# Level-2 odd-column sums moved to GpSimd through a padded level-1 buffer, with one slot's stores split into smaller DMAs

A Trainium2 kernel in raw Bass, reviewed for correctness before it was run.

## The reference

~~~python
import numpy as np
import jax
import jax.numpy as jnp
def _softmax(x, axis=-1):
    return jax.nn.softmax(x, axis=axis)
def _gelu(x):
    return jax.nn.gelu(x, approximate=True)
def _silu(x):
    return jax.nn.silu(x)
def _sigmoid(x):
    return jax.nn.sigmoid(x)
def _layernorm(x, axis=-1, eps=1e-5):
    m = jnp.mean(x, axis=axis, keepdims=True)
    v = jnp.var(x, axis=axis, keepdims=True)
    return (x - m) / jnp.sqrt(v + eps)
def _scatter_add(tgt, idx, src, axis=0):
    return tgt.at[idx].add(src)
def _segment_sum(src, seg, n):
    return jax.ops.segment_sum(src, seg, n)
kernel_name = 'mk_conv_preact_d1_conv_nchw32_7370de'
def setup_inputs(seed: int = 0):
    np.random.seed(seed)
    _w = jnp.asarray
    def _rec_inputs():
        import jax
        import jax.numpy as jnp
        _gk = jax.random.key(seed)
        x = 1.508e-05 + 1 * jax.random.normal(jax.random.fold_in(_gk, 1), (8, 32, 512, 512), jnp.float32)
        return x
    x = _rec_inputs()
    def _L0_conv_setup():
        import jax, jax.numpy as jnp
        import numpy as np
        LEVELS = 3
        def _wavelet_pyramid(x, levels=LEVELS):
            B, C, H, W = x.shape
            k1 = jnp.array([0.25, 0.5, 0.25], dtype=x.dtype)
            K = jnp.outer(k1, k1)[None, None]
            result = x
            for level in range(levels):
                sh, sw = (H // 2 ** level, W // 2 ** level)
                if min(sh, sw) <= 2:
                    break
                temp = result[:, :, :sh, :sw].reshape(B * C, 1, sh, sw)
                approx = jax.lax.conv_general_dilated(temp, K, window_strides=(1, 1), padding='SAME', dimension_numbers=('NCHW', 'OIHW', 'NCHW'))
                down = approx[:, :, ::2, ::2][:, :, :sh // 2, :sw // 2]
                result = result.at[:, :, :sh // 2, :sw // 2].set(down.reshape(B, C, sh // 2, sw // 2))
            return result
        key = jax.random.key(seed)
        x = jax.random.normal(key, (8, 32, 512, 512), dtype=jnp.float32)
        return {'x': x}
    _L0_conv_all = _L0_conv_setup()
    _L0_conv_in = {k: v for k, v in _L0_conv_all.items() if k in ()}
    del _L0_conv_all
    return {
        "x": x,
    }
def reference(x):
    import jax
    import jax.numpy as jnp
    def _L0_conv_ref(x):
        import jax, jax.numpy as jnp
        import numpy as np
        LEVELS = 3
        def _wavelet_pyramid(x, levels=LEVELS):
            B, C, H, W = x.shape
            k1 = jnp.array([0.25, 0.5, 0.25], dtype=x.dtype)
            K = jnp.outer(k1, k1)[None, None]
            result = x
            for level in range(levels):
                sh, sw = (H // 2 ** level, W // 2 ** level)
                if min(sh, sw) <= 2:
                    break
                temp = result[:, :, :sh, :sw].reshape(B * C, 1, sh, sw)
                approx = jax.lax.conv_general_dilated(temp, K, window_strides=(1, 1), padding='SAME', dimension_numbers=('NCHW', 'OIHW', 'NCHW'))
                down = approx[:, :, ::2, ::2][:, :, :sh // 2, :sw // 2]
                result = result.at[:, :, :sh // 2, :sw // 2].set(down.reshape(B, C, sh // 2, sw // 2))
            return result
        return _wavelet_pyramid(x, LEVELS)
    def _gn(v, G=16, eps=1e-5):
        B_, C_, H_, W_ = v.shape
        g = v.reshape(B_, G, C_ // G, H_, W_)
        m = jnp.mean(g, axis=(2, 3, 4), keepdims=True)
        s = jnp.var(g, axis=(2, 3, 4), keepdims=True)
        return ((g - m) / jnp.sqrt(s + eps)).reshape(v.shape)
    def _ln_c(v, eps=1e-6):
        m = jnp.mean(v, axis=1, keepdims=True)
        s = jnp.var(v, axis=1, keepdims=True)
        return (v - m) / jnp.sqrt(s + eps)
    def _ln_t(v, eps=1e-5):
        m = jnp.mean(v, axis=-1, keepdims=True)
        s = jnp.var(v, axis=-1, keepdims=True)
        return (v - m) / jnp.sqrt(s + eps)
    def _to_tokens(v):
        B_, C_, H_, W_ = v.shape
        return v.reshape(B_, C_, H_ * W_).transpose(0, 2, 1)
    def _from_tokens(t, like):
        B_, C_, H_, W_ = like.shape
        return t.transpose(0, 2, 1).reshape(B_, C_, H_, W_)
    x = x + _L0_conv_ref(_gn(x))
    return x
_drawn_inputs = setup_inputs
def setup_inputs(seed=0):
    import zlib
    import numpy as np
    out = dict(_drawn_inputs(seed))
    spreads = {}
    factors = {}
    for name, (base, spread) in spreads.items():
        noise = np.random.default_rng([zlib.crc32(name.encode()), seed]).standard_normal(out[name].shape)
        drawn = base * np.exp(spread * noise) if base else spread * noise
        out[name] = jnp.asarray(drawn.astype(out[name].dtype))
    for name, factor in factors.items():
        out[name] = (out[name] * factor).astype(out[name].dtype)
    return out
~~~

## The kernel before

This version passed the check below.

~~~python
from contextlib import ExitStack
import concourse.bass as bass
from concourse import mybir
F32 = mybir.dt.float32
BF16 = mybir.dt.bfloat16
ALU = mybir.AluOpType
ACT = mybir.ActivationFunctionType
P = 128
HP = P // 2
EPS = 1e-5
CG = 2
HALVES = 2
RPP = 2
QUAD = CG * RPP
SLOTS = 8
LAG = 1
LAG_L3 = 2
def pyramid_kernel(nc: bass.Bass, x: bass.AP, out: bass.AP):
    B, C, H, W = x.shape
    G = B * C // CG
    N = CG * H * W
    ROWS = CG * HALVES * RPP
    TOP = CG * RPP
    W1, W2, W3 = W // 2, W // 4, W // 8
    assert H == HALVES * RPP * P and G % SLOTS == 0 and G > SLOTS and CG * W1 <= 512
    def halves_of(a):
        f = a.rearrange("b (g c) (f r) w -> f (b g) c r w", c=CG, f=HALVES)
        top = f[0].rearrange("(l k) c (p s) w -> l k p c (s w)", k=SLOTS, s=RPP)
        bottom = f[1].rearrange("(l k) c (q s) w -> l k q c (s w)", k=SLOTS, s=QUAD)
        return top, bottom
    x_half, out_half = halves_of(x), halves_of(out)
    with ExitStack() as ctx:
        def sb(name, shape, dt=F32):
            return ctx.enter_context(nc.sbuf_tensor(name, shape, dt))
        def psum(name, shape):
            return ctx.enter_context(nc.psum_tensor(name, shape, F32))
        def sem(name):
            return ctx.enter_context(nc.semaphore(name))
        xs = sb("xs", [P, SLOTS, ROWS * W])
        h1 = sb("h1", [P, 2, ROWS, W1])
        a1 = sb("a1", [P, 2, HALVES, CG, W1])
        l1 = sb("l1", [P, 2, CG, RPP, W1])
        l2 = sb("l2", [P, 2, CG, W2])
        squares = sb("squares", [P, ROWS * W], BF16)
        hsum = sb("hsum", [P, 2])
        sides = sb("sides", [P, 2, ROWS])
        junk8 = sb("junk8", [P, ROWS])
        negm = sb("negm", [P, 2])
        negm_e = sb("negm_e", [P, 2])
        col_fix = sb("col_fix", [P, 2, TOP])
        sumsq = sb("sumsq", [P, 2])
        std = sb("std", [P, 2])
        ve = sb("ve", [P, 2])
        r0 = sb("r0", [P, 2])
        newt = sb("newt", [P, 2, 4])
        r = sb("r", [P, 2])
        r_plus1 = sb("r_plus1", [P, 2])
        negmr = sb("negmr", [P, 2])
        w1_prev, w1_even, w1_odd = (sb(n, [P, P]) for n in ("w1_prev", "w1_even", "w1_odd"))
        w1_above = sb("w1_above", [P, P])
        w2_first, w2_second = sb("w2_first", [P, P]), sb("w2_second", [P, P])
        w2_first2, w2_second2 = sb("w2_first2", [P, P]), sb("w2_second2", [P, P])
        w3_odd, w3_even, w3_keep = sb("w3_odd", [P, P]), sb("w3_even", [P, P]), sb("w3_keep", [P, P])
        mean_w, var_w = sb("mean_w", [P, P]), sb("var_w", [P, P])
        edge = sb("edge", [P, 1])
        one, three, half_t = sb("one", [P, 1]), sb("three", [P, 1]), sb("half_t", [P, 1])
        col_t = sb("col_t", [P, TOP])
        eps_t = sb("eps_t", [P, 1])
        l1_ps = [psum(f"l1_ps{i}", [P, RPP, CG, W1]) for i in range(2)]
        l2_ps = [psum(f"l2_ps{i}", [P, 512]) for i in range(2)]
        mean_ps = psum("mean_ps", [P, 512])
        var_ps = psum("var_ps", [P, 512])
        x_loaded = [sem(f"x_loaded{i}") for i in range(SLOTS)]
        x_stored = [sem(f"x_stored{i}") for i in range(SLOTS)]
        consts_ready = sem("consts_ready")
        const_step = sem("const_step")
        h1_part = sem("h1_part")
        sides_ready = sem("sides_ready")
        h1_ready = sem("h1_ready")
        a1_ready = sem("a1_ready")
        mean_ready = sem("mean_ready")
        negm_ready = sem("negm_ready")
        negm_e_ready = sem("negm_e_ready")
        sumsq_ready = sem("sumsq_ready")
        var_ready = sem("var_ready")
        std_ready = sem("std_ready")
        r0_ready = sem("r0_ready")
        newt_step = sem("newt_step")
        r_ready = sem("r_ready")
        coef_ready = sem("coef_ready")
        l1_ps_ready = sem("l1_ps_ready")
        l1_ready = sem("l1_ready")
        l1_fixed = sem("l1_fixed")
        scaled = sem("scaled")
        l1_added = sem("l1_added")
        l2_ps_ready = sem("l2_ps_ready")
        l2_ready = sem("l2_ready")
        l3_ps_ready = sem("l3_ps_ready")
        l2_added = sem("l2_added")
        block = ctx.enter_context(nc.Block())
        LAPS = G // SLOTS
        HEAD = [(0, u) for u in range(SLOTS)]
        TAIL = [(LAPS, u) for u in range(LAG_L3)]
        def exists(base, k):
            return not isinstance(base, int) or 0 <= base + k < G
        def later(base, k, n):
            return not isinstance(base, int) or base + k >= n
        def rows(slot):
            return xs[:, slot, :].rearrange("p (r w) -> p r w", w=W)
        def top_of(slot):
            return xs[:, slot, 0:TOP * W].rearrange("p (c s w) -> p c s w", c=CG, s=RPP)
        def bottom_of(slot):
            return xs[:, slot, TOP * W:]
        def half_of(slot, f):
            if f == 0:
                return xs[:, slot, 0:TOP * W].rearrange("p (c n) -> p c n", c=CG)
            return bottom_of(slot)
        @block.sync
        def _(sp):
            def load(lap, slot):
                if later(lap, 0, 1):
                    sp.wait_ge(x_stored[slot], 16 * HALVES * lap)
                for f in range(HALVES):
                    sp.dma_start(half_of(slot, f), x_half[f][lap, slot]).then_inc(x_loaded[slot], 16)
            for lap in range(LAPS):
                for slot in range(SLOTS):
                    load(lap, slot)
            for slot in range(SLOTS):
                sp.wait_ge(x_stored[slot], 16 * HALVES * LAPS)
        @block.gpsimd
        def _(pool):
            count = [0]
            def ordered(ins):
                count[0] += 1
                ins.then_inc(const_step, 1)
                pool.wait_ge(const_step, count[0])
            def place(view, base, pattern, fill, p_step=1):
                ordered(nc.gpsimd.affine_select(out=view, in_=view, compare_op=ALU.not_equal, fill=fill,
                                                base=base, pattern=pattern, channel_multiplier=p_step))
            def halves(w):
                return w[:].rearrange("p (s q) -> p s q", s=2)
            for w in (w1_prev, w1_even, w1_odd, w1_above, w2_first, w2_second, w3_odd, w3_keep):
                nc.gpsimd.memset(w[:], 0.0)
            nc.gpsimd.memset(mean_w[:], -0.5 / N)
            nc.gpsimd.memset(var_w[:], 1.0 / N)
            nc.gpsimd.memset(col_t[:], -0.25)
            nc.gpsimd.memset(edge[:], 1.0)
            nc.gpsimd.memset(one[:], 1.0)
            nc.gpsimd.memset(three[:], 3.0)
            nc.gpsimd.memset(half_t[:], 0.5)
            ordered(nc.gpsimd.memset(eps_t[:], EPS))
            half = P // 2
            place(w1_prev[:], 1, [[-2, P]], 1 / 16)
            place(w1_even[:], 0, [[-2, P]], 1 / 16)
            place(w1_odd[:], -1, [[-2, P]], 1 / 16)
            place(w1_above[:], 2, [[-2, P]], 1 / 16)
            place(halves(w2_first), 0, [[-1, 2], [-2, half]], 2 / 16)
            place(halves(w2_second), 0, [[-1, 2], [-2, half]], 1 / 16)
            place(halves(w2_second), 1, [[-1, 2], [-2, half]], 1 / 16)
            ordered(nc.gpsimd.tensor_scalar(w2_first2[:], w2_first[:], 2.0, 0.0, ALU.mult, ALU.add))
            ordered(nc.gpsimd.tensor_scalar(w2_second2[:], w2_second[:], 2.0, 0.0, ALU.mult, ALU.add))
            third = halves(w3_odd)[:, :, 0:half // 2]
            place(third, 0, [[-1, 2], [-2, half // 2]], 2 / 16)
            place(third, -half, [[-1, 2], [-2, half // 2]], 1 / 16)
            place(third, 1 - half, [[-1, 2], [-2, half // 2]], 1 / 16)
            place(w3_odd[:, 0:1], 1 - half, [[0, 1]], 0.0)
            place(halves(w3_keep)[:, :, half // 2:half], -half // 2, [[-half, 2], [-1, half // 2]], 1.0)
            ordered(nc.gpsimd.tensor_scalar(w3_even[:], w3_odd[:], 2.0, 0.0, ALU.mult, ALU.add))
            place(edge[:], 0, [[0, 1]], 0.75)
            top_row = col_t[:].rearrange("p (c s) -> p c s", c=CG)[:, :, 0]
            ordered(nc.gpsimd.tensor_tensor(top_row, top_row, edge[:].to_broadcast([P, CG]), ALU.mult))
            nc.gpsimd.memset(junk8[:], 0.0).then_inc(consts_ready, 1)
            def coefs(base, k):
                b = k % 2
                c = slice(b, b + 1)
                n = base + k
                pool.wait_ge(r0_ready, n + 1)
                if later(base, k, 2):
                    pool.wait_ge(scaled, n - 1)
                    pool.wait_ge(l1_added, n - 1)
                    pool.wait_ge(l2_added, n - 1)
                nc.gpsimd.tensor_tensor(newt[:, b, 0:1], r0[:, c], r0[:, c], ALU.mult).then_inc(newt_step, 1)
                nc.gpsimd.tensor_tensor(newt[:, b, 3:4], r0[:, c], half_t[:], ALU.mult)
                pool.wait_ge(newt_step, 3 * n + 1)
                nc.gpsimd.tensor_tensor(newt[:, b, 1:2], newt[:, b, 0:1], ve[:, c], ALU.mult).then_inc(newt_step, 1)
                pool.wait_ge(newt_step, 3 * n + 2)
                nc.gpsimd.tensor_tensor(newt[:, b, 2:3], three[:], newt[:, b, 1:2],
                                        ALU.subtract).then_inc(newt_step, 1)
                pool.wait_ge(newt_step, 3 * n + 3)
                nc.gpsimd.tensor_tensor(r[:, c], newt[:, b, 2:3], newt[:, b, 3:4], ALU.mult).then_inc(r_ready, 1)
                pool.wait_ge(r_ready, n + 1)
                nc.gpsimd.tensor_tensor(r_plus1[:, c], r[:, c], one[:], ALU.add)
                nc.gpsimd.tensor_tensor(negmr[:, c], negm[:, c], r[:, c], ALU.mult).then_inc(coef_ready, 1)
            def step(lap, u):
                base = lap * SLOTS
                k = u - LAG
                if exists(base, k):
                    coefs(base, k)
                if exists(base, u):
                    b = u % 2
                    c = slice(b, b + 1)
                    n = base + u
                    pool.wait_ge(negm_ready, n + 1)
                    if later(base, u, 2):
                        pool.wait_ge(l1_ready, n - 1)
                        pool.wait_ge(l1_fixed, n - 1)
                    nc.gpsimd.tensor_tensor(negm_e[:, c], negm[:, c], edge[:], ALU.mult)
                    nc.gpsimd.tensor_tensor(col_fix[:, b], negm[:, c].to_broadcast([P, TOP]), col_t[:],
                                            ALU.mult).then_inc(negm_e_ready, 1)
                    pool.wait_ge(negm_e_ready, n + 1)
                    pool.wait_ge(l1_ready, n + 1)
                    col = l1[:, b].rearrange("p c s w -> p (c s) w")[:, :, 0]
                    nc.gpsimd.tensor_tensor(col, col, col_fix[:, b], ALU.add).then_inc(l1_fixed, 1)
            for lap, u in HEAD:
                step(lap, u)
            with pool.Fori(1, LAPS) as lap:
                for u in range(SLOTS):
                    step(lap, u)
            for lap, u in TAIL:
                step(lap, u)
        @block.vector
        def _(dve):
            def rstd(base, k):
                d = slice(k % 2, k % 2 + 1)
                dve.wait_ge(std_ready, base + k + 1)
                if later(base, k, 2):
                    dve.wait_ge(coef_ready, base + k - 1)
                nc.vector.reciprocal(r0[:, d], std[:, d])
                nc.vector.tensor_scalar(ve[:, d], var_ps[:, d], EPS, None, ALU.add).then_inc(r0_ready, 1)
            def add_level1(base, k):
                b = k % 2
                d = slice(b, b + 1)
                top, l1v = top_of(k % SLOTS), l1[:, b]
                dve.wait_ge(r_ready, base + k + 1)
                dve.wait_ge(l1_fixed, base + k + 1)
                for s in range(RPP):
                    right = top[:, :, s, W2:W1]
                    nc.vector.scalar_tensor_tensor(right, l1v[:, :, s, W2:W1], r[:, d], right, ALU.mult, ALU.add)
                for s in range(RPP):
                    below = top[HP:P, :, s, 0:W2]
                    last = nc.vector.scalar_tensor_tensor(below, l1v[HP:P, :, s, 0:W2], r[HP:P, d], below, ALU.mult,
                                                          ALU.add)
                last.then_inc(l1_added, 1)
            def add_corner(base, k):
                b = k % 2
                d = slice(b, b + 1)
                img = top_of(k % SLOTS)
                dve.wait_ge(l3_ps_ready, base + k + 1)
                for s in range(RPP):
                    level = l2_ps[b][HP * s:HP * (s + 1), 0:CG * W2].rearrange("p (c w) -> p c w", c=CG)
                    corner = img[0:HP, :, s, 0:W2]
                    last = nc.vector.scalar_tensor_tensor(corner, level, r[0:HP, d], corner, ALU.mult, ALU.add)
                last.then_inc(l2_added, 1)
            def step(lap, u):
                base = lap * SLOTS
                b = u % 2
                k = u - LAG
                make = exists(base, u)
                if make:
                    dve.wait_ge(x_loaded[u], 16 * HALVES * (lap + 1))
                    if later(base, u, 2):
                        dve.wait_ge(l1_ps_ready, base + u - 1)
                    v = rows(u)
                    nc.vector.scalar_tensor_tensor(h1[:, b], v[:, :, 0:W:2], 2.0, v[:, :, 1:W:2], ALU.mult,
                                                   ALU.add).then_inc(h1_part, 1)
                if exists(base, k):
                    rstd(base, k)
                if make:
                    dve.wait_ge(h1_part, base + u + 1)
                    nc.vector.tensor_tensor(sides[:, b], h1[:, b, :, 0], v[:, :, W - 1], ALU.add).then_inc(sides_ready, 1)
                    nc.vector.scalar_tensor_tensor(h1[:, b, :, 1:W1], v[:, :, 1:W - 2:2], 1.0, h1[:, b, :, 1:W1],
                                                   ALU.mult, ALU.add,
                                                   accum_out=hsum[:, b:b + 1]).then_inc(h1_ready, 1)
                    dve.wait_ge(h1_ready, base + u + 1)
                    hp = h1[:, b].rearrange("p (i s) w -> p i s w", s=RPP)
                    av = a1[:, b].rearrange("p f c w -> p (f c) w")
                    nc.vector.scalar_tensor_tensor(av, hp[:, :, 0], 2.0, hp[:, :, 1], ALU.mult,
                                                   ALU.add).then_inc(a1_ready, 1)
                if exists(base, u - LAG_L3):
                    add_corner(base, u - LAG_L3)
                if exists(base, k):
                    add_level1(base, k)
            for lap, u in HEAD:
                step(lap, u)
            with dve.Fori(1, LAPS) as lap:
                for u in range(SLOTS):
                    step(lap, u)
            rstd(G, -1)
            add_level1(G, -1)
            add_corner(G, -2)
            add_corner(G, -1)
        @block.tensor
        def _(pe):
            pe.wait_ge(consts_ready, 1)
            def mean(base, u):
                b = u % 2
                pe.wait_ge(sides_ready, base + u + 1)
                if later(base, u, 1):
                    pe.wait_ge(negm_ready, base + u)
                dst = mean_ps[:, 0:ROWS]
                nc.tensor.matmul(dst, mean_w[:], sides[:, b], start=True, stop=False)
                pe.wait_ge(h1_ready, base + u + 1)
                nc.tensor.matmul(mean_ps[:, 0:1], mean_w[:], hsum[:, b:b + 1], start=False,
                                 stop=True).then_inc(mean_ready, 1)
            def level1(base, u):
                b = u % 2
                even, odd = l1_ps[b][:, 0], l1_ps[b][:, 1]
                second = h1[:, b, 0:TOP].rearrange("p (c s) w -> p c s w", s=RPP)[:, :, 1]
                quad, twice = h1[:, b, TOP:ROWS], {0: a1[:, b, 1, 0], 2: a1[:, b, 1, 1]}
                here = (w1_even[:, 0:HP], w1_odd[:, 0:HP])
                above = (w1_above[:, 0:HP], w1_prev[:, 0:HP])
                mid, nxt = w1_even[:, 0:HP], w1_odd[:, 0:HP]
                def top(dst, w, src, c, **flags):
                    return nc.tensor.matmul(dst[0:HP, c], w, src[:, c], **flags)
                def bottom(dst, w, src, c, **flags):
                    return nc.tensor.matmul(dst[HP:P, c], w[c], src, **flags)
                if later(base, u, 2):
                    pe.wait_ge(l1_ready, base + u - 1)
                nc.tensor.matmul(even, w1_prev[:], second, start=True, stop=False)
                for c in range(CG):
                    top(odd, mid, second, c, start=c == 0, stop=False)
                    bottom(odd, here, quad[:, 1], c, start=c == 0, stop=False)
                for c in range(CG):
                    bottom(even, above, quad[:, 3], c, start=False, stop=False)
                pe.wait_ge(a1_ready, base + u + 1)
                a_top = a1[:, b, 0]
                for c in range(CG):
                    top(even, mid, a_top, c, start=False, stop=c == 1)
                    bottom(even, here, twice[0], c, start=False, stop=c == 1)
                top(odd, nxt, a_top, 0, start=False, stop=False)
                bottom(odd, here, twice[2], 0, start=False, stop=False)
                variance(base, u)
                top(odd, nxt, a_top, 1, start=False, stop=True)
                bottom(odd, here, twice[2], 1, start=False, stop=True).then_inc(l1_ps_ready, 1)
            def variance(base, u):
                b = u % 2
                pe.wait_ge(sumsq_ready, base + u + 1)
                if later(base, u, 1):
                    pe.wait_ge(r0_ready, base + u)
                nc.tensor.matmul(var_ps[:, b:b + 1], var_w[:], sumsq[:, b:b + 1], start=True,
                                 stop=True).then_inc(var_ready, 1)
            def level2(base, u):
                b = u % 2
                pe.wait_ge(l1_fixed, base + u + 1)
                if later(base, u, 2):
                    pe.wait_ge(l2_added, base + u - 1)
                dst = l2_ps[b][:, 0:CG * W2].rearrange("p (c w) -> p c w", c=CG)
                src = l1[:, b]
                for s, (plain, twice) in enumerate(((w2_first, w2_first2), (w2_second, w2_second2))):
                    nc.tensor.matmul(dst, twice[:], src[:, :, s, 0:W1:2], start=s == 0, stop=False)
                    nc.tensor.matmul(dst, plain[:], src[:, :, s, 1:W1:2], start=False, stop=False)
                    last = nc.tensor.matmul(dst[:, :, 1:W2], plain[:], src[:, :, s, 1:W1 - 2:2], start=False,
                                            stop=s == 1)
                last.then_inc(l2_ps_ready, 1)
            def level3(base, k):
                pe.wait_ge(l2_ready, base + k + 1)
                src = l2[:, k % 2]
                dst = l2_ps[k % 2][:, 0:CG * W2].rearrange("p (c w) -> p c w", c=CG)
                nc.tensor.matmul(dst[:, :, 0:W3], w3_even[:], src[:, :, 0:W2:2], start=True, stop=False)
                nc.tensor.matmul(dst[:, :, 0:W3], w3_odd[:], src[:, :, 1:W2:2], start=False, stop=False)
                nc.tensor.matmul(dst[:, :, 1:W3], w3_odd[:], src[:, :, 1:W2 - 2:2], start=False, stop=False)
                nc.tensor.matmul(dst[:, :, 0:W3], w3_keep[:], src[:, :, 0:W3], start=False,
                                 stop=True).then_inc(l3_ps_ready, 1)
            def step(base, u):
                if exists(base, u):
                    mean(base, u)
                if exists(base, u - LAG_L3):
                    level3(base, u - LAG_L3)
                if exists(base, u):
                    level1(base, u)
                if exists(base, u - LAG):
                    level2(base, u - LAG)
            for u in range(2):
                step(0, u)
            with pe.Fori(1, G // 2) as pair:
                for u in range(2):
                    step(2 * pair, u)
            level2(G, -1)
            level3(G, -2)
            level3(G, -1)
        @block.scalar
        def _(act):
            act.wait_ge(consts_ready, 1)
            def moments(base, u):
                b = u % 2
                act.wait_ge(mean_ready, base + u + 1)
                if later(base, u, 2):
                    act.wait_ge(coef_ready, base + u - 1)
                nc.scalar.activation(junk8[:], mean_ps[:, 0:ROWS], ACT.Identity,
                                     accum_out=negm[:, b:b + 1]).then_inc(negm_ready, 1)
                act.wait_ge(negm_ready, base + u + 1)
                if later(base, u, 2):
                    act.wait_ge(var_ready, base + u - 1)
                nc.scalar.activation(squares[:], xs[:, u % SLOTS, :], ACT.Square, bias=negm[:, b:b + 1],
                                     accum_out=sumsq[:, b:b + 1]).then_inc(sumsq_ready, 1)
            def evacuate1(base, u):
                b = u % 2
                c = slice(b, b + 1)
                act.wait_ge(l1_ps_ready, base + u + 1)
                act.wait_ge(negm_e_ready, base + u + 1)
                if later(base, u, 2):
                    act.wait_ge(l1_added, base + u - 1)
                    act.wait_ge(l2_ps_ready, base + u - 1)
                nc.scalar.activation(l1[:, b, :, 0], l1_ps[b][:, 0], ACT.Identity, bias=negm_e[:, c])
                nc.scalar.activation(l1[:, b, :, 1], l1_ps[b][:, 1], ACT.Identity,
                                     bias=negm[:, c]).then_inc(l1_ready, 1)
            def root(base, u):
                c = slice(u % 2, u % 2 + 1)
                act.wait_ge(var_ready, base + u + 1)
                if later(base, u, 2):
                    act.wait_ge(r0_ready, base + u - 1)
                nc.scalar.activation(std[:, c], var_ps[:, c], ACT.Sqrt, bias=eps_t[:]).then_inc(std_ready, 1)
            def evacuate2(base, u):
                b = u % 2
                act.wait_ge(l2_ps_ready, base + u + 1)
                if later(base, u, 2):
                    act.wait_ge(l3_ps_ready, base + u - 1)
                nc.scalar.activation(l2[:, b].rearrange("p c w -> p (c w)"), l2_ps[b][:, 0:CG * W2],
                                     ACT.Identity).then_inc(l2_ready, 1)
            def scale_beside(base, k):
                c = slice(k % 2, k % 2 + 1)
                act.wait_ge(coef_ready, base + k + 1)
                beside = top_of(k % SLOTS)[:, :, :, W1:W]
                nc.scalar.activation(beside, beside, ACT.Identity, bias=negmr[:, c], scale=r_plus1[:, c])
            def scale_bottom(base, k):
                c = slice(k % 2, k % 2 + 1)
                bottom = bottom_of(k % SLOTS)
                nc.scalar.activation(bottom, bottom, ACT.Identity, bias=negmr[:, c],
                                     scale=r_plus1[:, c]).then_inc(scaled, 1)
            def store(lap, k):
                n = lap * SLOTS + k
                slot, back = k % SLOTS, k // SLOTS
                act.wait_ge(scaled, n + 1)
                act.wait_ge(l1_added, n + 1)
                act.wait_ge(l2_added, n + 1)
                for f in range(HALVES):
                    nc.scalar.dma_start(out_half[f][lap + back, slot], half_of(slot, f)).then_inc(x_stored[slot], 16)
            def store_half(lap, k, f):
                n = lap * SLOTS + k
                slot, back = k % SLOTS, k // SLOTS
                act.wait_ge(scaled, n + 1)
                if f == 0:
                    act.wait_ge(l1_added, n + 1)
                    act.wait_ge(l2_added, n + 1)
                nc.scalar.dma_start(out_half[f][lap + back, slot], half_of(slot, f)).then_inc(x_stored[slot], 16)
            def step(lap, u):
                base = lap * SLOTS
                make, done = exists(base, u), exists(base, u - LAG)
                if make:
                    moments(base, u)
                if exists(base, u - LAG_L3):
                    store(lap, u - LAG_L3)
                if done:
                    scale_beside(base, u - LAG)
                if make:
                    root(base, u)
                    evacuate1(base, u)
                if done:
                    scale_bottom(base, u - LAG)
                    evacuate2(base, u - LAG)
            for lap, u in HEAD:
                step(lap, u)
            with act.Fori(1, LAPS) as lap:
                for u in range(SLOTS):
                    step(lap, u)
            store_half(LAPS, -2, 1)
            scale_beside(G, -1)
            scale_bottom(G, -1)
            store_half(LAPS, -1, 1)
            evacuate2(G, -1)
            store_half(LAPS, -2, 0)
            store_half(LAPS, -1, 0)
def kernel(x):
    import numpy as np
    import concourse.bacc as bacc
    from concourse.bass_utils import run_bass_kernel_spmd
    x = np.ascontiguousarray(x)
    nc = bacc.Bacc("TRN2", target_bir_lowering=False, num_devices=1)
    x_in = nc.dram_tensor("x_dram", x.shape, F32, kind="ExternalInput").ap()
    y_out = nc.dram_tensor("y_dram", x.shape, F32, kind="ExternalOutput").ap()
    pyramid_kernel(nc, x_in, y_out)
    r = run_bass_kernel_spmd(nc, [{"x_dram": x}], core_ids=[0])
    return r.results[0]["y_dram"]
~~~

## The change

Each level-2 group took six matmuls, two of them because odd columns and shifted odd columns were multiplied separately by the same weights. GpSimd now adds the two odd neighbours into `pairs`, reading a level-1 buffer with two zero columns on its left, so level 2 needs four matmuls, all of full width. The store of the top half of slot 3 is also cut so that one channel goes out as 120 and 8 partitions. That takes some load off one DMA engine, and the loader's store counts are adjusted to match.

~~~diff
--- before.py
+++ after.py
@@ -12,10 +12,12 @@
 HALVES = 2
 RPP = 2
 QUAD = CG * RPP
 SLOTS = 8
+SPARED = 3
 LAG = 1
 LAG_L3 = 2
+PAD = 2
 def pyramid_kernel(nc: bass.Bass, x: bass.AP, out: bass.AP):
     B, C, H, W = x.shape
     G = B * C // CG
     N = CG * H * W
@@ -38,9 +40,11 @@
             return ctx.enter_context(nc.semaphore(name))
         xs = sb("xs", [P, SLOTS, ROWS * W])
         h1 = sb("h1", [P, 2, ROWS, W1])
         a1 = sb("a1", [P, 2, HALVES, CG, W1])
-        l1 = sb("l1", [P, 2, CG, RPP, W1])
+        l1_pad = sb("l1_pad", [P, 2, CG * RPP, PAD + W1])
+        l1 = l1_pad[:, :, :, PAD:].rearrange("p b (c s) w -> p b c s w", c=CG)
+        pairs = sb("pairs", [P, 2, CG * RPP, W2])
         l2 = sb("l2", [P, 2, CG, W2])
         squares = sb("squares", [P, ROWS * W], BF16)
         hsum = sb("hsum", [P, 2])
         sides = sb("sides", [P, 2, ROWS])
@@ -90,8 +94,9 @@
         coef_ready = sem("coef_ready")
         l1_ps_ready = sem("l1_ps_ready")
         l1_ready = sem("l1_ready")
         l1_fixed = sem("l1_fixed")
+        pairs_ready = sem("pairs_ready")
         scaled = sem("scaled")
         l1_added = sem("l1_added")
         l2_ps_ready = sem("l2_ps_ready")
         l2_ready = sem("l2_ready")
@@ -104,8 +109,10 @@
         def exists(base, k):
             return not isinstance(base, int) or 0 <= base + k < G
         def later(base, k, n):
             return not isinstance(base, int) or base + k >= n
+        def stores_of(slot):
+            return 4 if slot == SPARED else HALVES
         def rows(slot):
             return xs[:, slot, :].rearrange("p (r w) -> p r w", w=W)
         def top_of(slot):
             return xs[:, slot, 0:TOP * W].rearrange("p (c s w) -> p c s w", c=CG, s=RPP)
@@ -118,16 +125,16 @@
         @block.sync
         def _(sp):
             def load(lap, slot):
                 if later(lap, 0, 1):
-                    sp.wait_ge(x_stored[slot], 16 * HALVES * lap)
+                    sp.wait_ge(x_stored[slot], 16 * stores_of(slot) * lap)
                 for f in range(HALVES):
                     sp.dma_start(half_of(slot, f), x_half[f][lap, slot]).then_inc(x_loaded[slot], 16)
             for lap in range(LAPS):
                 for slot in range(SLOTS):
                     load(lap, slot)
             for slot in range(SLOTS):
-                sp.wait_ge(x_stored[slot], 16 * HALVES * LAPS)
+                sp.wait_ge(x_stored[slot], 16 * stores_of(slot) * LAPS)
         @block.gpsimd
         def _(pool):
             count = [0]
             def ordered(ins):
@@ -140,8 +147,9 @@
             def halves(w):
                 return w[:].rearrange("p (s q) -> p s q", s=2)
             for w in (w1_prev, w1_even, w1_odd, w1_above, w2_first, w2_second, w3_odd, w3_keep):
                 nc.gpsimd.memset(w[:], 0.0)
+            nc.gpsimd.memset(l1_pad[:].rearrange("p b r w -> p (b r) w")[:, :, 0:PAD], 0.0)
             nc.gpsimd.memset(mean_w[:], -0.5 / N)
             nc.gpsimd.memset(var_w[:], 1.0 / N)
             nc.gpsimd.memset(col_t[:], -0.25)
             nc.gpsimd.memset(edge[:], 1.0)
@@ -190,8 +198,15 @@
                 nc.gpsimd.tensor_tensor(r[:, c], newt[:, b, 2:3], newt[:, b, 3:4], ALU.mult).then_inc(r_ready, 1)
                 pool.wait_ge(r_ready, n + 1)
                 nc.gpsimd.tensor_tensor(r_plus1[:, c], r[:, c], one[:], ALU.add)
                 nc.gpsimd.tensor_tensor(negmr[:, c], negm[:, c], r[:, c], ALU.mult).then_inc(coef_ready, 1)
+            def add_pairs(base, k):
+                b = k % 2
+                if later(base, k, 2):
+                    pool.wait_ge(l2_ps_ready, base + k - 1)
+                odd = l1_pad[:, b]
+                nc.gpsimd.tensor_tensor(pairs[:, b], odd[:, :, PAD + 1:PAD + W1:2], odd[:, :, PAD - 1:PAD + W1 - 2:2],
+                                        ALU.add).then_inc(pairs_ready, 1)
             def step(lap, u):
                 base = lap * SLOTS
                 k = u - LAG
                 if exists(base, k):
@@ -206,8 +221,11 @@
                         pool.wait_ge(l1_fixed, n - 1)
                     nc.gpsimd.tensor_tensor(negm_e[:, c], negm[:, c], edge[:], ALU.mult)
                     nc.gpsimd.tensor_tensor(col_fix[:, b], negm[:, c].to_broadcast([P, TOP]), col_t[:],
                                             ALU.mult).then_inc(negm_e_ready, 1)
+                if exists(base, k):
+                    add_pairs(base, k)
+                if exists(base, u):
                     pool.wait_ge(negm_e_ready, n + 1)
                     pool.wait_ge(l1_ready, n + 1)
                     col = l1[:, b].rearrange("p c s w -> p (c s) w")[:, :, 0]
                     nc.gpsimd.tensor_tensor(col, col, col_fix[:, b], ALU.add).then_inc(l1_fixed, 1)
@@ -344,14 +362,15 @@
                 pe.wait_ge(l1_fixed, base + u + 1)
                 if later(base, u, 2):
                     pe.wait_ge(l2_added, base + u - 1)
                 dst = l2_ps[b][:, 0:CG * W2].rearrange("p (c w) -> p c w", c=CG)
-                src = l1[:, b]
-                for s, (plain, twice) in enumerate(((w2_first, w2_first2), (w2_second, w2_second2))):
-                    nc.tensor.matmul(dst, twice[:], src[:, :, s, 0:W1:2], start=s == 0, stop=False)
-                    nc.tensor.matmul(dst, plain[:], src[:, :, s, 1:W1:2], start=False, stop=False)
-                    last = nc.tensor.matmul(dst[:, :, 1:W2], plain[:], src[:, :, s, 1:W1 - 2:2], start=False,
-                                            stop=s == 1)
+                even = l1[:, b, :, :, 0:W1:2]
+                pair = pairs[:, b].rearrange("p (c s) w -> p c s w", c=CG)
+                nc.tensor.matmul(dst, w2_first2[:], even[:, :, 0], start=True, stop=False)
+                nc.tensor.matmul(dst, w2_second2[:], even[:, :, 1], start=False, stop=False)
+                pe.wait_ge(pairs_ready, base + u + 1)
+                nc.tensor.matmul(dst, w2_first[:], pair[:, :, 0], start=False, stop=False)
+                last = nc.tensor.matmul(dst, w2_second[:], pair[:, :, 1], start=False, stop=True)
                 last.then_inc(l2_ps_ready, 1)
             def level3(base, k):
                 pe.wait_ge(l2_ready, base + k + 1)
                 src = l2[:, k % 2]
@@ -432,10 +451,17 @@
                 slot, back = k % SLOTS, k // SLOTS
                 act.wait_ge(scaled, n + 1)
                 act.wait_ge(l1_added, n + 1)
                 act.wait_ge(l2_added, n + 1)
-                for f in range(HALVES):
-                    nc.scalar.dma_start(out_half[f][lap + back, slot], half_of(slot, f)).then_inc(x_stored[slot], 16)
+                dst, src = out_half[0][lap + back, slot], half_of(slot, 0)
+                if slot != SPARED:
+                    nc.scalar.dma_start(dst, src).then_inc(x_stored[slot], 16)
+                else:
+                    most = P - P // 16
+                    nc.scalar.dma_start(dst[:, 0], src[:, 0]).then_inc(x_stored[slot], 16)
+                    nc.scalar.dma_start(dst[0:most, 1], src[0:most, 1]).then_inc(x_stored[slot], 16)
+                    nc.scalar.dma_start(dst[most:P, 1], src[most:P, 1]).then_inc(x_stored[slot], 16)
+                nc.scalar.dma_start(out_half[1][lap + back, slot], half_of(slot, 1)).then_inc(x_stored[slot], 16)
             def store_half(lap, k, f):
                 n = lap * SLOTS + k
                 slot, back = k % SLOTS, k // SLOTS
                 act.wait_ge(scaled, n + 1)
~~~

## The check

The check is the build for the chip, then a run in the instruction-level simulator with its race detector on. The run must end, and the outputs must be finite and agree with the reference within bounds. The ways it can end:

A. it passes
B. a data race: two accesses to the same memory (SBUF, PSUM or DRAM) that nothing orders, a PSUM bank conflict among them
C. a semaphore race: a wait that different increments can meet, or an increment or clear that is not ordered with a wait and can change what the wait sees
D. deadlock or hang: instructions wait on each other for ever, whether the build finds the cycle, the simulator stops, or the run times out
E. NaN or inf turns up in an output or on the way
F. wrong values: finite, but they differ from the reference by more than the check allows
G. a read of memory that was never written or still holds another tile's data, or an access out of bounds
H. the build refuses the kernel: no space, an operand or instruction that the hardware rules do not allow, or a check of the builder such as low-precision accumulation
I. the chip stops the program with an error

## The review, before the run

Sizes used: G = 128 groups, LAPS = 16, W1 = 256, W2 = 128.

**Indices and padding.** A row of `l1_pad` has 258 columns. `odd[:, :, PAD + 1:PAD + W1:2]` takes 3, 5, …, 257, which is 128 elements. `odd[:, :, PAD - 1:PAD + W1 - 2:2]` takes 1, 3, …, 255, also 128. So `pairs[j]` is l1[2j+1] + l1[2j-1], and column 1 supplies the zero for j = 0. The old code reached the same result by starting its third matmul at column 1. Weights match: `w2_first2` and `w2_second2` on even columns, the plain ones on the sums.

**Uninitialised reads.** The pad memset covers both buffers and all four rows. It stands before `ordered(nc.gpsimd.memset(eps_t[:], EPS))`, whose wait covers earlier Pool memsets. ACT writes only from PAD onward.

**l1 into `add_pairs`.** ACT writes it in `evacuate1`. Pool passed `pool.wait_ge(l1_ready, n + 1)` for group k in step k, and `add_pairs(k)` runs in step k+1. The column-0 fix of group k has no Pool-side wait on `l1_fixed` before this read. However, column 0 sits at padded index 2, and the read touches only odd indices, so no bytes overlap. This is the least trusted place.

**Reuse of l1.** ACT rewrites buffer b for group n after `l2_ps_ready` reaches n-1. Level 2 of group n-2 raised that count after `pe.wait_ge(pairs_ready, base + u + 1)`. The new Pool reader is therefore covered transitively.

**Reuse of pairs.** `pool.wait_ge(l2_ps_ready, base + k - 1)` means level 2 of group k-2, the last reader of that half, has finished. PE reads only after `pairs_ready` reaches k+1.

**Counts of `pairs_ready`.**
- HEAD gives k = 0..6, seven increments.
- Fifteen laps give eight each.
- TAIL's step (16, 0) gives group 127; step (16, 1) gives none.
- The total is 128, and the final `level2(G, -1)` waits for 128.
- `n` and `b` are set in the first `exists(base, u)` block and used in the second under the same condition.

**Deadlock.** PE step u runs mean(u), level3(u-2), level1(u), then level2(u-1), which waits for pairs(u-1). Pool reaches that in step u after coefs(u-1) and negm(u).
- negm(u) needs PE mean(u), which is earlier in the same PE step.
- ACT's `moments(u)` follows evacuate2(u-2), which needs level2(u-2) and pairs(u-2) from Pool step u-1. That Pool step needs only moments(u-1), which opens ACT step u-1.
- `negm_e_ready` is raised before `add_pairs`, so `evacuate1(u)` does not wait for the sums.
- In the tail, pairs(127) follows coefs(127), which needs `l2_added` at 126. DVE supplies that in its last loop step. No cycle.

**Stores.** Slot 3 issues channel 0, channel 1 partitions 0..119, channel 1 partitions 120..127, and the bottom half. That is four DMAs, matching `stores_of`.
- Per lap, `x_stored[3]` gains 64; the load waits for 64·lap and the end for 1024.
- The other slots keep 32 per lap and 512 in all.
- `store_half` serves only k = -2 and -1, slots 6 and 7, so slot 3 never takes the two-DMA path.
- Each wait asks for every increment issued so far, because the next store in a slot depends on the load that waited.
- The Trainium skill's DMA page says a smaller engine count still totals 16, so 120 or 8 partitions do not change the sums.
- Destination ranges are disjoint, and the four stores of slot 3 follow the same three waits.

**PSUM.** Level 2 still opens one group with `start=True`, and no other matmul enters that bank while PE waits for `pairs`. Guards on `l2_added` and `l3_ps_ready` are unchanged, and `evacuate2` runs after the last matmul.

**Space and build.** Before small buffers, SBUF use is about 181 KiB per partition of roughly 208 usable. `l1` is now a view; its `(c s)` split and merge have regular strides, and GpSimd touches only SBUF. Slicing a destination already indexed by `lap` is new here but adds only constant offsets.

**Numerics.** Only the fp32 summation order changes.

Chances: A 89%, B 4%, C 1%, D 2%, E 0.5%, F 1%, G 0.5%, H 1.5%, I 0.5%.

Forecast: A

## The result

The version passed the check. It also gave the right result on a Trainium2 chip.

## Which parts matter

Each of these was run through the same check:

- the change without its part at lines 129 to 144 (from `sp.wait_ge(x_stored[slot], 16 * HALVES * LAPS)`) of the kernel before: read memory that it had not written, or went out of bounds ("RuntimeError: Attempt to read data for sbuf tensor l1_pad (id: 9) accessed memory that's partially uninitialized")
- the change without its part at lines 348 to 437 (from `src = l1[:, b]`) of the kernel before: deadlocked ("DeadlockException: Deadlock detected! / simulate(): machine quiescent with 5 timeline(s) still parked — deadlock: /   core 0 I-1231: parked on SemWait { wait: SyncWait { sync_type: semaphore, id: 103, ant_name: Some("x_loaded3"), wait_mode: sem_ge_reg, wait_value: None, wait_reg: Some("DVE_tmp_1153") }, receive_overhead_ns: 11 }")

## Why

**The pad.** `add_pairs` reads `odd[:, :, PAD - 1:PAD + W1 - 2:2]`, which starts at padded column 1. ACT writes `l1` only from column 2 onward, so the sole writer of column 1 is `nc.gpsimd.memset(l1_pad[:].rearrange("p b r w -> p (b r) w")[:, :, 0:PAD], 0.0)`. The first run decides this point. Without that part the simulator reported "Attempt to read data for sbuf tensor l1_pad (id: 9) accessed memory that's partially uninitialized". The same part held the new final wait on `x_stored`, but the message names `l1_pad`, so the memset is what that run missed. What the old final wait of 512 on slot 3 would have done was not reached.

**Column 0.** Pool fixes column 0 at padded index 2, and `add_pairs` reads only indices 1, 3, …, 257. The two share no bytes, and the detector raised nothing. A slice from `PAD` instead of `PAD - 1`, with its stop one column further to keep 128 elements, would have read the even columns, column 0 among them, and given wrong sums (not run).

**The `pairs` handshake.** PE reaches `level2` of group k after `l1_fixed` for k, but Pool raises that count one step before it adds the pairs of k. Only `pe.wait_ge(pairs_ready, base + u + 1)` orders the write before the read. Dropping it would let PE read an unwritten or older half (not run). The counts are 7 in HEAD, 15 × 8 in the loop and 1 in TAIL, 128 in all, which is what `level2(G, -1)` asks for.

**Reuse of `pairs` and `l1`.** Before rewriting a half, Pool waits `l2_ps_ready` up to k-1, which means level 2 of group k-2 is done. In the same Pool step, `pool.wait_ge(l2_added, n - 1)` in `coefs` already implies this through level 3, so that reuse is covered twice. ACT rewrites `l1` after the same `l2_ps_ready` count, which now also follows Pool's read.

**No cycle.** In step u Pool first waits `negm_ready` for u and then adds the pairs of u-1. PE in step u runs `mean(base, u)` first and `level2` of u-1 last. The mean that Pool needs is therefore earlier in PE's order than the wait on Pool. With `mean` after `level2`, PE would already stop in `variance`, whose `sumsq_ready` needs that mean (not run). TAIL has no such `negm_ready` wait.

**Store counts.** Slot 3 now gains 4 × 16 = 64 per lap and the loader waits `16 * stores_of(slot) * lap`. The second run decides this. It kept that wait but put back the two-DMA store and the old level 2.
- ACT's HEAD store of group 3 then leaves `x_stored[3]` at 32.
- SP's load for lap 1, slot 3 waits for 64 and stops there.
- DVE in lap 1 at u = 3 waits for `x_loaded[3]` at 64, which holds 32 from lap 0.
- The next store to slot 3 is group 11's, which needs that load.

The report, parked on `x_loaded3` with a DVE register, fits this. The opposite slip, four stores with a wait of 32 per lap, could let a load overwrite a slot still being stored (not run).

**Not settled.** Neither run isolates `pairs_ready`, the `l2_ps_ready` wait in `add_pairs`, or the partition split at 120. These rest on the code and on the full version passing.

## On a chip

The version gave the right result on a Trainium2 chip, so its numbers do not rest on the simulator alone, though one right run does not prove every ordering. Whether it is faster is open: no timing is shown, and the Trainium skill's SBUF page says a GpSimd instruction that reads SBUF contends with a VectorE instruction that has two SBUF inputs.

## The review in hindsight

The forecast was right. Three steps carried it. The review worked out the `pairs` slices with numbers and found the memset to be what supplies column 1, which the first run confirmed. It matched 64 increments per lap on slot 3 against the loader's wait, and the second run failed on exactly that pairing. It also noted that `mean` comes earlier in the PE step than the new wait, which rules out the Pool–PE cycle.

The place it trusted least, the column-0 fix beside the stride-2 read, was closed by its own parity argument; the detector agreed. It did not notice that `l2_added` in `coefs` already covers the reuse of `pairs`, but that only makes the case stronger. Its "That Pool step needs only moments(u-1)" passes over the waits in `coefs`, such as `r0_ready`, and the `l2_ps_ready` wait; the waits in `coefs` are as they were before the change, and no flaw that bears on the forecast shows.

## What to carry to other kernels

When a buffer gains padding, check that every padded column a strided slice reaches has a writer; here leaving the memset out was an uninitialised read. When one slot's transfer is split into more DMAs, check every wait on that semaphore against the new count: a wait that expects more increments than are issued stopped the kernel at the second use of the slot, and one that expects fewer could pass before the data has landed (not run). The Trainium skill's DMA page says a transfer on fewer engines still raises its semaphore by 16, so count DMAs, not partitions, and check that the wait asks for the sum of all those issued, since a smaller count does not tell which bytes have landed.
